# A change to a kernel

A Trainium2 kernel in raw Bass. Each change is traced through the code before it is run; then its result is given, and at the end why.

## The inputs

The reference program's inputs, by name, type and shape:

~~~text
x: float32 [4096, 128]
adj: int32 [4096, 4096]
L0_gnn_w_qkv: float32 [128, 384]
L0_gnn_w_proj: float32 [128, 128]
L0_gnn_b_proj: float32 [128]
L0_gnn_w1: float32 [128, 512]
L0_gnn_b1: float32 [512]
L0_gnn_w2: float32 [512, 128]
L0_gnn_b2: float32 [128]
L0_gnn_g1: float32 [128]
L0_gnn_be1: float32 [128]
L0_gnn_g2: float32 [128]
L0_gnn_be2: float32 [128]
L1_gnn_Wt: float32 [64, 128]
L1_gnn_bt: float32 [64]
L1_gnn_Wa: float32 [1, 64]
L1_gnn_ba: float32 [1]
L1_gnn_Wp: float32 [128, 64]
L1_gnn_bp: float32 [128]
L1_gnn_gamma: float32 [128]
L1_gnn_beta: float32 [128]
~~~

## The kernel

This version passes the check below. Parts that the changes do not touch are left out, as marked.

~~~python
from contextlib import ExitStack
import concourse.bass as bass
from concourse import mybir
F32 = mybir.dt.float32
BF16 = mybir.dt.bfloat16
I32 = mybir.dt.int32
ALU = mybir.AluOpType
ACT = mybir.ActivationFunctionType
AX = mybir.AxisListType
ds = bass.ds
P = 128
D = 128
H, HD = 8, 16
HG = H // 2
CH = 512
SUB = CH // P
VW = HD + 1
RT = 32
FF = 512
HID = 64
# ... lines 21 to 24 left out
EPS = 1e-5
SLOTS = 6
LEAD = 4
MRING = 8
MGROUP = 4
MAHEAD = 4
def gnn_kernel(nc, x, adj, adj_t, wq_rows, wk_rows, wv, w_proj, b_proj, w1, b1, w2, b2, g1, be1, g2, be2,
               Wt, wt_t, bt, Wa, ba, wp2, bp, gamma, beta, out):
    N = x.shape[0]
    NT, NC = N // P, N // CH
    TLS = 2 * NC * NT
# ... lines 36 to 38 left out
    m_dram = nc.dram_tensor("mask_t", (NC, P, NT, CH), BF16).ap()
    a_dram = nc.dram_tensor("attn_t", (NC, P, 2, CH), F32).ap()
    shift_dram = nc.dram_tensor("shift_t", (3 * H, N), BF16).ap()
    with ExitStack() as ctx:
        def sb(name, shape, dt):
            return ctx.enter_context(nc.sbuf_tensor(name, shape, dt))
        def sem(name):
            return ctx.enter_context(nc.semaphore(name))
# ... lines 47 to 50 left out
        m01 = sb("m01", [P, MRING, CH], BF16)
        acc_sb = sb("acc_sb", [P, 2, CH], F32)
        tail_words = sb("tail_words", [P, 3840], F32)
        q_shift = sb("q_shift", [P, 2, N], BF16)
# ... lines 55 to 61 left out
        cols = sb("cols", [P, 16], F32)
        small = sb("small", [P, 8, 16], F32)
        flag = sb("flag", [P, 2], I32)
        ps = ctx.enter_context(nc.psum_tensor("ps", [P, 8, CH], F32))
        k_pack = kq[:, 0:4 * N].rearrange("p (g i n) -> p g i n", g=2, i=2)
        q_pack = kq[:, 4 * N:10 * N].rearrange("p (g i n) -> p g i n", g=2, i=3)
        edges = kq[:, :].rearrange("p (s t q) -> p s t q", s=5, t=NT // 2)
        bank16 = [ps[:, b, :].bitcast(BF16) for b in range(8)]
        pool_words = probs[:, :, :, :].rearrange("p a b c -> p (a b c)")
# ... lines 71 to 119 left out
        scored = sem("scored")
        premasked = sem("premasked")
        opened = sem("opened")
# ... lines 123 to 125 left out
        acc_copied = [sem("acc_copied0"), sem("acc_copied1")]
        acc_stored = sem("acc_stored")
        def taker(*areas):
            at = [0, 0]
            def take(*shape):
                n = 1
                for s in shape:
                    n *= s
                if at[1] + n > areas[at[0]].shape[1]:
                    at[0], at[1] = at[0] + 1, 0
                    assert at[0] < len(areas)
                words = areas[at[0]]
                at[1] += n
                assert at[1] <= words.shape[1]
                v = words[:, at[1] - n:at[1]]
                return v.rearrange("p (a b) -> p a b", b=shape[-1]) if len(shape) > 1 else v
# ... lines 142 to 149 stand in the diff
        bproj_r, b2_r, bp_r, gamma_r, beta_r = lb(D), lb(D), lb(D), lb(D), lb(D)
        bt_r, wa_r, ba_r = lb(HID + 1), lb(HID), lb(1)
# ... lines 152 to 168 stand in the diff
        NM = FF // P
        HALF = NT // 2
        ERING = 5
        B_FF, B_OUT, B_ACC, B_TURN, B_HID, B_PROJ = 0, 2, 3, 5, 6, 7
        tail_in = sem("tail_in")
        acc_in = [sem("acc_in0"), sem("acc_in1")]
        wa_made, wa_copied, bt_step = sem("wa_made"), sem("wa_copied"), sem("bt_step")
# ... lines 176 to 178 left out
        projected = sem("projected")
# ... lines 180 to 185 stand in the diff
        hid_done, hid_made, hsum_made = sem("hid_done"), sem("hid_made"), sem("hsum_made")
        h_hi_made, h_rest_made, h_mid_made, h_lo_made = (sem("h_hi_made"), sem("h_rest_made"), sem("h_mid_made"),
                                                         sem("h_lo_made"))
        hsum_zeroed = sem("hsum_zeroed")
        edges_in = [sem(f"edges_in{u}") for u in range(ERING)]
        edges_used = sem("edges_used")
# ... lines 192 to 205 stand in the diff
                sp.wait_ge(xb_made, c - 1)
# ... lines 207 to 218 stand in the diff
                             (wa_c[0:HID, :], Wa.rearrange("a b -> b a"))):
                sp.dma_start(dst, src).then_inc(tail_in, 16)
            for r, v in ((bproj_r, b_proj), (b2_r, b2), (bp_r, bp), (gamma_r, gamma), (beta_r, beta),
                         (bt_r[:, 0:HID], bt), (wa_r, Wa.rearrange("a b -> (a b)")), (ba_r, ba)):
                sp.dma_start(r, v.rearrange("(a n) -> a n", a=1).to_broadcast([P, v.shape[0]])).then_inc(tail_in, 16)
# ... lines 224 to 227 left out
                sp.dma_start(dst, src.rearrange("(p a) -> p a", a=1)).then_inc(tail_in, 16)
# ... lines 229 to 266 stand in the diff
                pool.wait_ge(x2_made, c + 1)
                nc.gpsimd.tensor_tensor(x2_sb[:, c * SUB:(c + 1) * SUB, :], x2, per_row(bp_r), ALU.add)\
                    .then_inc(x2b_made, 1)
            def hidden_sum(c):
                pool.wait_ge(hid_made, c + 1)
                if c == 0:
                    pool.wait_ge(hsum_zeroed, 1)
                else:
# ... lines 275 to 283 stand in the diff
                x2_bias(i)
                if i + 1 < NC:
                    x1_bias(i + 1)
                if i + 2 < NC:
                    input_bias(i + 2)
                if i >= 1:
# ... lines 290 to 311 stand in the diff
                    act.wait_ge(projected, c)
                nc.scalar.activation(attT, ps[:, B_TURN, :], ACT.Copy).then_inc(attT_made, 1)
# ... lines 314 to 325 left out
            def turned_x2(c):
# ... lines 327 to 329 left out
                nc.scalar.activation(x2T, ps[:, B_HID, :], ACT.Copy).then_inc(x2T_made, 1)
            def hidden_high(c):
                act.wait_ge(hid_made, c + 1)
                nc.scalar.activation(h3[:, c * SUB:(c + 1) * SUB, 0:HID], hid[:, :, 0:HID], ACT.Copy)\
                    .then_inc(h_hi_made, 1)
            def hidden_middle(c):
                act.wait_ge(h_rest_made, c + 1)
# ... lines 337 to 342 stand in the diff
                gelu(i, 1)
# ... lines 344 to 358 left out
            hidden_middle(NC - 1)
# ... lines 360 to 385 stand in the diff
            dve.wait_ge(bt_step, 1)
            nc.vector.tensor_reduce(bt_r[:, HID:HID + 1], small[:, 0:4, :], AX.XY, ALU.add).then_inc(bt_step, 1)
            dve.wait_ge(bt_step, 2)
            nc.vector.tensor_tensor(bt_r[:, HID:HID + 1], bt_r[:, HID:HID + 1], ba_r, ALU.add).then_inc(bt_step, 1)
            def normalise_att(c):
# ... lines 391 to 395 left out
                nc.vector.reciprocal(rl.rearrange("p (a h) -> p a h", h=HG),
                                     t[:, :, :, :, HD].rearrange("p g s h -> p (g s) h")).then_inc(rl_made, 1)
# ... lines 398 to 407 left out
            def first_sum(c):
                dve.wait_ge(projected, c + 1)
                dve.wait_ge(xb_made, c + 1)
# ... lines 411 to 427 stand in the diff
                    dve.wait_ge(h2_turned, c)
                for s in range(SUB):
                    last = nc.vector.tensor_scalar(h2[:, s, :], x1[:, s, :], mv2[:, s, 0:1],
                                                   rstd2[:, s:s + 1], ALU.subtract, ALU.mult)
                last.then_inc(h2_made, 1)
            def second_sum(c):
# ... lines 434 to 438 left out
                nc.vector.tensor_tensor(x2, by_tile(B_OUT), x1b, ALU.add).then_inc(x2_made, 1)
# ... lines 440 to 447 left out
            def hidden_parts(c):
                at = slice(c * SUB, (c + 1) * SUB)
# ... lines 450 to 455 left out
            def hidden_low(c):
                at = slice(c * SUB, (c + 1) * SUB)
                dve.wait_ge(h_mid_made, c + 1)
# ... lines 459 to 467 stand in the diff
                if i + 1 < NC:
                    first_sum(i + 1)
                    normalise_x1(i + 1)
# ... lines 471 to 483 left out
            nc.vector.tensor_tensor(e1, s_row, mx, ALU.subtract)
            nc.vector.tensor_scalar(e0, mx, -1.0, NEG, ALU.mult, ALU.add).then_inc(row_step, 1)
# ... lines 486 to 502 stand in the diff
                                               op0=ALU.mult, op1=ALU.add).then_inc(den_step, 1)
                dve.wait_ge(den_step, 4 * j + 2)
                nc.vector.reciprocal(den, den).then_inc(den_step, 1)
                dve.wait_ge(den_step, 4 * j + 3)
# ... lines 507 to 552 stand in the diff
                                                   acc[c % 2][:, g, s * P:(s + 1) * P], identf[:, :])
                last.then_inc(acc_turned, 1)
            def turn_att(c):
# ... lines 556 to 558 left out
                for s in range(SUB):
                    last = nc.tensor.transpose(ps[:, B_TURN, s * P:(s + 1) * P],
                                               att[:, s * H:(s + 1) * H, :].rearrange("p h d -> p (h d)"),
                                               identf[:, :])
                last.then_inc(att_turned, 1)
            def project(c):
# ... lines 565 to 572 stand in the diff
                pe.wait_ge(h2_made, c + 1)
# ... lines 574 to 577 left out
            def turn_x2(c):
                pe.wait_ge(x2_made, c + 1)
                if c >= 1:
                    pe.wait_ge(hid_made, c)
                else:
                    pe.wait_ge(wa_copied, 1)
                for s in range(SUB):
                    last = nc.tensor.transpose(ps[:, B_HID, s * P:(s + 1) * P], x2[:, s, :], identf[:, :])
                last.then_inc(x2_turned, 1)
# ... lines 587 to 603 left out
            def hidden(c):
                pe.wait_ge(x2T_made, c + 1)
                for s in range(SUB):
# ... lines 607 to 615 stand in the diff
                ff1(i, (0, 1))
# ... lines 617 to 626 left out
                if i + 1 < NC:
# ... lines 628 to 652 stand in the diff
                pe.wait_ge(x2_made, NC)
                for s in range(SUB):
# ... lines 655 to 694 stand in the diff
        def gm_part(n):
            gm_used[0] += n
            return pool_words[:, gm_used[0] - n:gm_used[0]]
# ... lines 698 to 790 left out
        def phase_end(eng, n):
            eng.drain().then_inc(phase, 1)
            eng.wait_ge(phase, 5 * n)
# ... lines 794 to 798 left out
        def _(sp):
# ... lines 800 to 804 left out
            def store_mask(G):
                sp.wait_ge(mask_made, MGROUP * (G + 1))
                c, t, at = G * MGROUP // NT, G * MGROUP % NT, (G % 2) * MGROUP
                sp.dma_start(m_dram[c, :, t:t + MGROUP, :], m01[:, at:at + MGROUP, :])\
                    .then_inc(mask_stored[G % 2], 16)
            def store_acc(c):
                for g in range(2):
                    sp.wait_ge(acc_copied[g], c + 1)
                    sp.dma_start(a_dram[c, :, g, :], acc_sb[:, g, :]).then_inc(acc_stored, 16)
# ... lines 814 to 818 left out
            for k, v in enumerate((g1, be1)):
                sp.dma_start(cols[:, k:k + 1], v.rearrange("(p a) -> p a", a=1)).then_inc(params_in, 16)
# ... lines 821 to 828 left out
            for G in range(GROUPS):
                store_mask(G)
                if G + 2 < GROUPS:
# ... lines 832 to 844 stand in the diff
            nc.gpsimd.memset(ident[:, :], 0.0)
# ... lines 846 to 853 left out
            nc.gpsimd.memset(cols[:, 9:10], EPS).then_inc(ident_zeroed, 1)
# ... lines 855 to 859 left out
            def root(j):
                at = slice(j * SUB, j * SUB + SUB)
                pool.wait_ge(var_made, j + 1)
                nc.gpsimd.tensor_scalar(rstd[:, at], mv[:, at, 1], EPS, None, ALU.add).then_inc(eps_added, 1)
# ... lines 864 to 866 left out
            def squares(j):
                at = slice(j * CH, j * CH + CH)
# ... lines 869 to 874 left out
            def low_part(j):
                at = slice(j * CH, j * CH + CH)
# ... lines 877 to 879 left out
            def make_mask(X):
                G = X // MGROUP
# ... lines 882 to 901 left out
            def post_mask(k):
                pr = probs[:, k % SLOTS, 0, 0:CH]
                pool.wait_ge(opened, k + 1)
                pool.wait_ge(mask_made, k // 2 + 1)
                nc.gpsimd.tensor_tensor(pr, pr, m01[:, (k // 2) % MRING, :], ALU.mult).then_inc(postmasked, 1)
            for k in range(TLS):
# ... lines 908 to 914 stand in the diff
            act.wait_ge(params_in, 80)
            def norm_turned(j):
# ... lines 917 to 919 left out
                nc.scalar.activation(hT[:, j % 2, :], ps[:, j % 2, :], ACT.Identity, bias=cols[:, 1:2],
                                     scale=cols[:, 0:1]).then_inc(hT_made, 1)
            def high_parts(j):
                at = slice(j * CH, j * CH + CH)
                for i in range(4):
# ... lines 925 to 929 left out
                    nc.scalar.activation(hi, ps[:, 2 + i, :], ACT.Copy).then_inc(hi_made, 1)
            def middle_parts(j):
                at = slice(j * CH, j * CH + CH)
# ... lines 933 to 950 left out
            def exp_direct(k):
                act.wait_ge(scored, k + 1)
                if k >= SLOTS:
                    act.wait_ge(pv_done, k - SLOTS + 1)
                nc.scalar.activation(probs[:, k % SLOTS, 0, 0:CH], ps[:, bank(k, 0), :], ACT.Exp, scale=UNIT)\
                    .then_inc(opened, 1)
            def exp_rest(k):
                pr = probs[:, k % SLOTS, :, :].rearrange("p a n -> p (a n)")[:, CH:HG * CH]
                act.wait_ge(premasked, 2 * k + 2)
                nc.scalar.activation(pr, pr, ACT.Exp, scale=UNIT).then_inc(exped, 1)
            for k in range(TLS + 1):
                if k < TLS:
# ... lines 963 to 969 stand in the diff
            def statistics(j):
# ... lines 971 to 987 left out
            def rests(j):
                at = slice(j * CH, j * CH + CH)
# ... lines 990 to 998 left out
            def low_parts(j):
                at = slice(j * CH, j * CH + CH)
# ... lines 1001 to 1045 left out
            def pre_mask(k, hh, n):
                b = bank(k, hh)
                dve.wait_ge(scored, k + 1)
# ... lines 1049 to 1053 left out
                nc.vector.scalar_tensor_tensor(out=pr, in0=m.to_broadcast([P, n, CH]), scalar=1.0,
                                               in1=ps[:, b:b + n, :], op0=ALU.subtract, op1=ALU.add)\
                    .then_inc(premasked, 1)
            def copy_acc(c, g):
                dve.wait_ge(pv_done, 2 * NT * (c + 1) - 1 + g)
                if c > 0:
                    dve.wait_ge(acc_stored, 32 * c)
                nc.vector.tensor_copy(acc_sb[:, g, :], ps[:, 6 + g, :]).then_inc(acc_copied[g], 1)
            for k in range(TLS):
                pre_mask(k, 1, 1)
                done = k - LEAD - 1 - 2 * NT + 2
# ... lines 1065 to 1074 stand in the diff
            def turn_x(j):
                pe.wait_ge(xn_made, j + 1)
# ... lines 1077 to 1095 left out
            def sum_squares(j):
                for i in range(4):
                    pe.wait_ge(sq_made, 4 * j + i + 1)
                    for s in range(SUB):
                        at = i * NT + j * SUB + s
# ... lines 1101 to 1123 left out
            def scores(k, shifted):
                c, t, g = k // (2 * NT), k % (2 * NT) // 2, k % 2
                keys, queries = slice(t * P, (t + 1) * P), slice(c * CH, (c + 1) * CH)
                if shifted:
                    pe.wait_ge(mask_made, k // 2 + 1)
                if k > 0:
                    pe.wait_ge(opened, k)
                    pe.wait_ge(premasked, 2 * k - 1)
                if shifted:
                    for hh in range(HG):
                        nc.tensor.matmul(ps[:, bank(k, hh), :], big_i[:, :], m01[:, (k // 2) % MRING, :],
                                         start=True, stop=False)
                        nc.tensor.matmul(ps[:, bank(k, hh), :], ones_b[rows(hh), :], low_big[rows(hh), :],
                                         start=False, stop=False)
                    for hh in range(HG):
                        nc.tensor.matmul(ps[:, bank(k, hh), :], ones_b[rows(hh), :], q_shift[rows(hh), g, queries],
                                         start=False, stop=False)
                for i in range(3):
                    for hh in range(HG):
                        last = nc.tensor.matmul(ps[:, bank(k, hh), :], k_pack[rows(hh), g, i % 2, keys],
                                                q_pack[rows(hh), g, i, queries],
                                                start=i == 0 and not shifted, stop=i == 2)
                last.then_inc(scored, 1)
            def products(k):
                c, t, g = k // (2 * NT), k % (2 * NT) // 2, k % 2
                if t == 0 and c > 0:
                    pe.wait_ge(acc_copied[g], c)
                pe.wait_ge(exped, k + 1)
                pe.wait_ge(postmasked, k + 1)
                for hh in range(HG):
                    h = g * HG + hh
                    last = nc.tensor.matmul(ps[RT * hh:RT * hh + VW, 6 + g, :],
                                            v_sb[:, t, h * VW:(h + 1) * VW],
                                            probs[:, k % SLOTS, hh // 2, (hh % 2) * CH:(hh % 2 + 1) * CH],
# ... lines 1158 to 1166 stand in the diff
            too_large = pe.value_load(flag[0:1, 0:1], min_val=0, max_val=1)
            with pe.If(too_large > 0):
# ... lines 1169 to 1176 stand in the diff
def kernel(**inputs):
# ... lines 1178 to 1184 left out
    for at, name in enumerate(("wq_rows", "wk_rows")):
# ... lines 1186 to 1198 left out
~~~

## The check

Each version is built for the chip and then run in the instruction-level simulator with its race detector on. The run must end, and the outputs must be finite and agree with the reference within bounds. A version can fail by a data race, a semaphore race, a deadlock, NaN or inf, wrong values, a read of memory that it has not written, or a refusal by the build. The simulator fills memory that was never written with NaN and refuses most reads of bytes that still belong to an earlier tile. The race detector takes semaphore waits and drains, with what follows from them, as order. Queue order serves between TensorE's matmuls and transposes, except in the row-tile case below; on another engine it does not order a compute instruction's write after an earlier compute instruction's read, whatever the distance. It also counts as data races, when nothing orders them, two engines on one PSUM bank and 32-partition quadrant, reads included; two matmuls from different row tiles of one tiling mode into one bank and quadrant; and two Pool instructions in which different Q7 cores both read or both write the same 16 partitions, the cores being counted from each operand's start partition. A wait on an engine's compute instruction covers its earlier compute instructions. Most reads of SBUF or PSUM bytes last written under another tensor's name are refused, padding included.

## Change 1, to the kernel above

~~~diff
--- before.py
+++ after.py
@@ -142,8 +142,9 @@
             return take
         v_words = v_sb[:, :, :].rearrange("p t k -> p (t k)")
         adj_words = adj_in[:, :, :, :].rearrange("p a t q -> p (a t q)").bitcast(F32)
-        m_words = m01[:, :, :].rearrange("p s q -> p (s q)").bitcast(F32)
-        wb = taker(pool_words, v_words, adj_words, m_words)
+        q_words = q_shift[:, :, :].rearrange("p g n -> p (g n)").bitcast(F32)
+        eb = taker(adj_words, q_words)
+        wb = taker(pool_words, v_words)
         lb = taker(tail_words)
         w1_sb, w2_sb, wp_sb, wp2_sb = lb(FF), lb(FF // P, D), lb(D), lb(D)
         wt_aug, wt_raw, wa_c = lb(HID + 2), lb(D), lb(1)
@@ -152,17 +153,17 @@
         b1_c, g2_c, be2_c = lb(FF // P), lb(1), lb(1)
         x2_sb = wb(NT, D)
         h3 = wb(NT * 96).bitcast(BF16).rearrange("p (t k) -> p t k", k=3 * HID)
-        acc, xr, xb = [lb(2, CH), wb(2, CH)], [lb(SUB, D), wb(SUB, D)], [wb(SUB, D), wb(SUB, D)]
-        att, attT, x1 = wb(SUB * H, HD), wb(CH), wb(SUB, D)
-        ff = wb(FF // P, CH)
-        h2, h2T, x2 = wb(SUB, D), wb(CH), wb(SUB, D)
-        x1b, x2T = wb(SUB, D), wb(CH)
-        hid, rest_h, hsum = wb(SUB, HID + 1), wb(SUB, HID), wb(SUB, HID)
+        acc, xr, xb = [lb(2, CH), eb(2, CH)], [lb(SUB, D), eb(SUB, D)], [eb(SUB, D), eb(SUB, D)]
+        att, attT, x1 = eb(SUB * H, HD), eb(CH), eb(SUB, D)
+        x1b, h2, h2T = eb(SUB, D), eb(SUB, D), eb(CH)
+        ff, hsum, onesf = eb(FF // P, CH), eb(SUB, HID), eb(P)
+        bn2, mv2, rl, rstd2 = eb(SUB, 6), eb(SUB, 2), eb(2 * SUB * HG), eb(SUB)
+        x2, x2T = wb(SUB, D), wb(CH)
+        hid, rest_h = wb(SUB, HID + 1), wb(SUB, HID)
         s_row, e1, e0, mx = wb(NT), wb(NT), wb(NT), wb(NT)
         b_sb, deg_sb, s_sb = wb(CH), wb(CH), wb(CH)
         x2c, y, y_out = wb(SUB, D), wb(SUB, D), wb(SUB, D)
-        csT, csum_w, onesf = wb(P), wb(D), wb(P)
-        bn2, mv2, rl, rstd2 = wb(SUB, 6), wb(SUB, 2), wb(2 * SUB * HG), wb(SUB)
+        csT, csum_w = wb(P), wb(D)
         ybn, ymv, yrs = wb(SUB, 6), wb(SUB, 2), wb(SUB)
         den, aw, ew = wb(SUB), wb(SUB), wb(SUB)
         BANK_A, BANK_B, BANK_D = (0, 3), (1, 4), (5, 7)
@@ -180,6 +181,7 @@
         xb_made = sem("xb_made")
         x1_made, bn2_made, mv2_made = sem("x1_made"), sem("bn2_made"), sem("mv2_made")
         eps2_added, rstd2_made, x1b_made = sem("eps2_added"), sem("rstd2_made"), sem("x1b_made")
+        warmed = sem("warmed")
         h2_made, h2_turned, h2T_made = sem("h2_made"), sem("h2_turned"), sem("h2T_made")
         ff1_done, gelu_made, ff2_done = sem("ff1_done"), sem("gelu_made"), sem("ff2_done")
         x2_made, x2b_made, x2_turned, x2T_made = sem("x2_made"), sem("x2b_made"), sem("x2_turned"), sem("x2T_made")
@@ -192,14 +194,18 @@
         row_step, e_made = sem("row_step"), sem("e_made")
         cs_done, cs_copied, csw_done, csw_made = sem("cs_done"), sem("cs_copied"), sem("csw_done"), sem("csw_made")
         b_copied, deg_copied, s_made = sem("b_copied"), sem("deg_copied"), sem("s_made")
+        deg_summed, low_summed, deg_done = sem("deg_summed"), sem("low_summed"), sem("deg_done")
         y_done = sem("y_done")
-        den_step, x2c_made, y_step, yr_step, y_normed = (sem("den_step"), sem("x2c_made"), sem("y_step"),
-                                                         sem("yr_step"), sem("y_normed"))
-        scaled, out_made, out_stored = sem("scaled"), sem("out_made"), sem("out_stored")
+        den_step, x2c_made, y_step, scaled = sem("den_step"), sem("x2c_made"), sem("y_step"), sem("scaled")
+        yr_added, yr_made = sem("yr_added"), sem("yr_made")
+        out_made, out_stored = sem("out_made"), sem("out_stored")
+        turns = [0, 2, 1] + list(range(3, 2 * NC))
         def per_row(v, n=D):
             return v.rearrange("p (a d) -> p a d", a=1).to_broadcast([P, SUB, n])
         def by_tile(b, n=D):
             return ps[:, b, 0:SUB * n].rearrange("p (s d) -> p s d", s=SUB)
+        def proj_bank(c):
+            return B_PROJ if c > 0 else B_FF + 1
         def load_sums(sp, c):
             if c >= 2:
                 sp.wait_ge(acc_turned, c - 1)
@@ -207,12 +213,12 @@
             sp.dma_start(acc[c % 2][:, :, :], a_dram[c, :, :, :]).then_inc(acc_in[c % 2], 16)
             sp.dma_start(xr[c % 2][:, :, :], x[c * CH:(c + 1) * CH, :].rearrange("(s p) d -> p s d", p=P))\
                 .then_inc(acc_in[c % 2], 16)
-        def load_edges(sp, n):
-            if n >= ERING:
-                sp.wait_ge(edges_used, n - ERING + 1)
-            j, half = n // 2, n % 2
-            sp.dma_start(edges[:, n % ERING, :, :], m_dram[j, :, half * HALF:(half + 1) * HALF, :])\
-                .then_inc(edges_in[n % ERING], 16)
+        def load_edges(sp, i):
+            if i >= ERING:
+                sp.wait_ge(edges_used, i - ERING + 1)
+            j, half = turns[i] // 2, turns[i] % 2
+            sp.dma_start(edges[:, i % ERING, :, :], m_dram[j, :, half * HALF:(half + 1) * HALF, :])\
+                .then_inc(edges_in[i % ERING], 16)
         def tail_parameters(sp):
             for dst, src in ((w1_sb, w1), (w2_sb[:, :, :], w2.rearrange("(m p) d -> p m d", p=P)),
                              (wp_sb, w_proj), (wp2_sb, wp2), (wt_aug[:, 0:HID], wt_t), (wt_raw[0:HID, :], Wt),
@@ -229,38 +235,40 @@
         N_TAIL_IN = 16 * (17 + NM)
         def tail_sync(sp):
             load_sums(sp, 1)
+            sp.wait_ge(scored, TLS)
             load_edges(sp, 0)
+            for g in range(2):
+                sp.wait_ge(acc_copied[g], NC)
+                sp.dma_start(a_dram[NC - 1, :, g, :], acc_sb[:, g, :]).then_inc(acc_stored, 16)
             load_sums(sp, 2)
             load_edges(sp, 1)
             for n in range(2, ERING):
                 load_sums(sp, n + 1)
                 load_edges(sp, n)
             for c in range(ERING + 1, NC):
+                if c == NC - 1:
+                    sp.wait_ge(acc_stored, 32 * NC)
                 load_sums(sp, c)
             for n in range(ERING, 2 * NC):
                 load_edges(sp, n)
-            sp.wait_ge(out_stored, 16 * NC)
+            sp.wait_ge(out_stored, 32 * NC)
         def tail_gpsimd(pool):
             pool.wait_ge(tail_in, N_TAIL_IN)
-            nc.gpsimd.memset(onesf, 1.0)
-            nc.gpsimd.memset(hsum, 0.0).then_inc(hsum_zeroed, 1)
+            pool.wait_ge(scored, TLS)
             def input_bias(c):
                 pool.wait_ge(acc_in[c % 2], 32 * (c // 2) + 32)
                 if c >= 2:
                     pool.wait_ge(x1_made, c - 1)
                 nc.gpsimd.tensor_tensor(xb[c % 2], xr[c % 2], per_row(bproj_r), ALU.add).then_inc(xb_made, 1)
             def root(c):
-                pool.wait_ge(mv2_made, c + 1)
-                if c >= 1:
-                    pool.wait_ge(h2_made, c)
-                nc.gpsimd.tensor_tensor(rstd2, mv2[:, :, 1], cols[:, 9:10].to_broadcast([P, SUB]), ALU.add)\
-                    .then_inc(eps2_added, 1)
                 pool.wait_ge(eps2_added, c + 1)
                 nc.gpsimd.tensor_tensor(rstd2, rstd2, cols[:, 8:9].to_broadcast([P, SUB]), ALU.pow)\
                     .then_inc(rstd2_made, 1)
             def x1_bias(c):
                 pool.wait_ge(x1_made, c + 1)
-                if c >= 1:
+                if c == 0:
+                    pool.wait_ge(h2_made, 1)
+                else:
                     pool.wait_ge(x2_made, c)
                 nc.gpsimd.tensor_tensor(x1b, x1, per_row(b2_r), ALU.add).then_inc(x1b_made, 1)
             def x2_bias(c):
@@ -275,9 +283,11 @@
                     pool.wait_ge(hsum_made, c)
                 nc.gpsimd.tensor_tensor(hsum, hsum, hid[:, :, 0:HID], ALU.add).then_inc(hsum_made, 1)
             input_bias(0)
+            nc.gpsimd.memset(onesf, 1.0)
+            nc.gpsimd.memset(hsum, 0.0).then_inc(hsum_zeroed, 1)
+            input_bias(1)
             root(0)
             x1_bias(0)
-            input_bias(1)
             for i in range(NC):
                 if i + 1 < NC:
                     root(i + 1)
@@ -290,22 +300,14 @@
                     hidden_sum(i - 1)
             hidden_sum(NC - 1)
             for j in range(NC):
-                pool.wait_ge(y_step, 3 * j + 3)
-                nc.gpsimd.tensor_tensor(yrs, ymv[:, :, 1], cols[:, 9:10].to_broadcast([P, SUB]), ALU.add)\
-                    .then_inc(yr_step, 1)
-                pool.wait_ge(yr_step, 2 * j + 1)
-                nc.gpsimd.tensor_tensor(yrs, yrs, cols[:, 8:9].to_broadcast([P, SUB]), ALU.pow)\
-                    .then_inc(yr_step, 1)
-                pool.wait_ge(y_normed, j + 1)
-                if j > 0:
-                    pool.wait_ge(out_stored, 16 * j)
-                nc.gpsimd.tensor_tensor(y_out, y, per_row(gamma_r), ALU.mult).then_inc(scaled, 1)
-                pool.wait_ge(scaled, j + 1)
-                nc.gpsimd.tensor_tensor(y_out, y_out, per_row(beta_r), ALU.add).then_inc(out_made, 1)
+                for u in range(2):
+                    at = slice(2 * u, 2 * u + 2)
+                    pool.wait_ge(yr_added, 2 * j + u + 1)
+                    nc.gpsimd.tensor_tensor(yrs[:, at], yrs[:, at], cols[:, 8:9].to_broadcast([P, 2]), ALU.pow)\
+                        .then_inc(yr_made, 1)
         def tail_scalar(act):
             act.wait_ge(tail_in, N_TAIL_IN)
-            act.wait_ge(wa_made, 1)
-            nc.scalar.activation(wt_aug[:, HID:HID + 1], ps[:, B_HID, 0:1], ACT.Copy).then_inc(wa_copied, 1)
+            nc.scalar.activation(small[:, 7, 0:1], cols[:, 9:10], ACT.Gelu_apprx_tanh).then_inc(warmed, 1)
             def turned_att(c):
                 act.wait_ge(att_turned, c + 1)
                 if c >= 1:
@@ -337,6 +339,8 @@
                 nc.scalar.activation(h3[:, c * SUB:(c + 1) * SUB, HID:2 * HID], rest_h, ACT.Copy)\
                     .then_inc(h_mid_made, 1)
             turned_att(0)
+            act.wait_ge(wa_made, 1)
+            nc.scalar.activation(wt_aug[:, HID:HID + 1], ps[:, B_HID, 0:1], ACT.Copy).then_inc(wa_copied, 1)
             turned_h2(0)
             for i in range(NC):
                 gelu(i, 0)
@@ -360,26 +364,34 @@
             act.wait_ge(row_step, 2)
             nc.scalar.activation(e1, e1, ACT.Exp)
             nc.scalar.activation(e0, e0, ACT.Exp).then_inc(e_made, 1)
-            act.wait_ge(cs_done, 1)
-            nc.scalar.activation(csT[0:HID, :], ps[0:HID, B_OUT, 0:P], ACT.Copy).then_inc(cs_copied, 1)
-            act.wait_ge(csw_done, 1)
-            nc.scalar.activation(csum_w, ps[:, B_OUT, P:2 * P], ACT.Copy).then_inc(csw_made, 1)
+            def neighbours(j):
+                act.wait_ge(deg_summed, j + 1)
+                if j > 0:
+                    act.wait_ge(deg_done, j)
+                nc.scalar.activation(deg_sb, ps[:, BANK_D[j % 2], :], ACT.Copy).then_inc(deg_copied, 1)
+            def low_sums(j):
+                act.wait_ge(low_summed, j + 1)
+                if j > 0:
+                    act.wait_ge(s_made, 2 * j)
+                nc.scalar.activation(b_sb, ps[:, BANK_B[j % 2], :], ACT.Copy).then_inc(b_copied, 1)
             def store(j):
-                act.wait_ge(out_made, j + 1)
-                act.dma_start(out[j * CH:(j + 1) * CH, :].rearrange("(s p) d -> p s d", p=P), y_out)\
-                    .then_inc(out_stored, 16)
+                for u in range(2):
+                    at = j * CH + u * CH // 2
+                    act.wait_ge(out_made, 2 * j + u + 1)
+                    act.dma_start(out[at:at + CH // 2, :].rearrange("(s p) d -> p s d", p=P),
+                                  y_out[:, 2 * u:2 * u + 2, :]).then_inc(out_stored, 16)
             for j in range(NC):
-                act.wait_ge(edges_used, 2 * j + 2)
-                if j > 0:
-                    act.wait_ge(s_made, j)
-                nc.scalar.activation(b_sb, ps[:, BANK_B[j % 2], :], ACT.Copy).then_inc(b_copied, 1)
-                if j > 0:
-                    act.wait_ge(y_done, j)
-                nc.scalar.activation(deg_sb, ps[:, BANK_D[j % 2], :], ACT.Copy).then_inc(deg_copied, 1)
-                if j > 0:
+                neighbours(j)
+                low_sums(j)
+                if j == 0:
+                    act.wait_ge(cs_done, 1)
+                    nc.scalar.activation(csT[0:HID, :], ps[0:HID, B_OUT, 0:P], ACT.Copy).then_inc(cs_copied, 1)
+                    act.wait_ge(csw_done, 1)
+                    nc.scalar.activation(csum_w, ps[:, B_OUT, P:2 * P], ACT.Copy).then_inc(csw_made, 1)
+                else:
                     store(j - 1)
             store(NC - 1)
-        def tail_vector(dve):
+        def tail_vector(dve, copy_acc):
             dve.wait_ge(tail_in, N_TAIL_IN)
             nc.vector.tensor_tensor(small[:, 0:4, :].rearrange("p a b -> p (a b)"), bt_r[:, 0:HID], wa_r, ALU.mult)\
                 .then_inc(bt_step, 1)
@@ -411,17 +423,19 @@
                 if c >= 1:
                     dve.wait_ge(x1b_made, c)
                     dve.wait_ge(h2_made, c)
-                nc.vector.tensor_tensor(x1, by_tile(B_PROJ), xb[c % 2], ALU.add).then_inc(x1_made, 1)
+                nc.vector.tensor_tensor(x1, by_tile(proj_bank(c)), xb[c % 2], ALU.add).then_inc(x1_made, 1)
                 dve.wait_ge(x1_made, c + 1)
                 for s in range(SUB):
                     last = nc.vector.bn_stats(bn2[:, s, :], x1[:, s, :])
                 last.then_inc(bn2_made, 1)
                 dve.wait_ge(bn2_made, c + 1)
-                if c >= 1:
-                    dve.wait_ge(rstd2_made, c)
                 for s in range(SUB):
                     last = nc.vector.bn_aggr(mv2[:, s, :], bn2[:, s, :])
                 last.then_inc(mv2_made, 1)
+                dve.wait_ge(mv2_made, c + 1)
+                if c >= 1:
+                    dve.wait_ge(h2_made, c)
+                nc.vector.tensor_scalar(rstd2, mv2[:, :, 1], EPS, None, ALU.add).then_inc(eps2_added, 1)
             def normalise_x1(c):
                 dve.wait_ge(rstd2_made, c + 1)
                 if c >= 1:
@@ -459,9 +473,11 @@
                 nc.vector.tensor_tensor(h3[:, at, 2 * HID:3 * HID], rest_h, h3[:, at, HID:2 * HID],
                                         ALU.subtract).then_inc(h_lo_made, 1)
             normalise_att(0)
+            for g in range(2):
+                copy_acc(NC - 1, g)
             first_sum(0)
+            normalise_x1(0)
             normalise_att(1)
-            normalise_x1(0)
             for i in range(NC):
                 if i >= 2:
                     hidden_low(i - 2)
@@ -486,17 +502,20 @@
             dve.wait_ge(e_made, 1)
             nc.vector.tensor_tensor(e1, e1, e0, ALU.subtract).then_inc(row_step, 1)
             dve.wait_ge(row_step, 3)
-            dve.wait_ge(csw_made, 1)
             def add_parts(j):
-                dve.wait_ge(b_copied, j + 1)
-                if j > 0:
-                    dve.wait_ge(y_done, j)
-                nc.vector.tensor_tensor(s_sb, ps[:, BANK_A[j % 2], :], b_sb, ALU.add).then_inc(s_made, 1)
+                for u in range(2):
+                    at = slice(u * CH // 2, (u + 1) * CH // 2)
+                    dve.wait_ge(b_copied, j + 1)
+                    dve.wait_ge(edges_used, turns.index(2 * j + 1) + 1)
+                    if j > 0:
+                        dve.wait_ge(y_done, 2 * j - 1 + u)
+                    nc.vector.tensor_tensor(s_sb[:, at], ps[:, BANK_A[j % 2], at], b_sb[:, at], ALU.add)\
+                        .then_inc(s_made, 1)
             def weights(j):
                 at = slice(j * SUB, (j + 1) * SUB)
-                dve.wait_ge(y_done, j + 1)
+                dve.wait_ge(deg_done, j + 1)
                 if j > 0:
-                    dve.wait_ge(y_step, 3 * j)
+                    dve.wait_ge(y_step, 6 * j)
                 nc.vector.tensor_tensor(den, ps[:, B_HID, 0:SUB], e1[:, at], ALU.mult).then_inc(den_step, 1)
                 dve.wait_ge(den_step, 4 * j + 1)
                 nc.vector.scalar_tensor_tensor(out=den, in0=e0[:, at], scalar=float(N), in1=den,
@@ -507,46 +526,61 @@
                 nc.vector.tensor_tensor(ew, e0[:, at], den, ALU.mult)
                 nc.vector.tensor_tensor(aw, e1[:, at], den, ALU.mult).then_inc(den_step, 1)
                 dve.wait_ge(den_step, 4 * j + 4)
+                if j == 0:
+                    dve.wait_ge(csw_made, 1)
                 for s in range(SUB):
                     last = nc.vector.scalar_tensor_tensor(out=x2c[:, s, :], in0=csum_w, scalar=ew[:, s:s + 1],
                                                           in1=x2_sb[:, j * SUB + s, :], op0=ALU.mult, op1=ALU.add)
                 last.then_inc(x2c_made, 1)
-            def residual(j):
+            def residual(j, u):
                 dve.wait_ge(x2c_made, j + 1)
+                dve.wait_ge(y_done, 2 * j + u + 1)
                 if j > 0:
-                    dve.wait_ge(scaled, j)
-                for s in range(SUB):
+                    dve.wait_ge(out_made, 2 * j - 1 + u)
+                for s in range(2 * u, 2 * u + 2):
                     last = nc.vector.scalar_tensor_tensor(out=y[:, s, :], in0=ps[:, B_OUT, s * D:(s + 1) * D],
                                                           scalar=aw[:, s:s + 1], in1=x2c[:, s, :],
                                                           op0=ALU.mult, op1=ALU.add)
                 last.then_inc(y_step, 1)
-                dve.wait_ge(y_step, 3 * j + 1)
-                for s in range(SUB):
+                dve.wait_ge(y_step, 6 * j + 3 * u + 1)
+                for s in range(2 * u, 2 * u + 2):
                     last = nc.vector.bn_stats(ybn[:, s, :], y[:, s, :])
                 last.then_inc(y_step, 1)
-                dve.wait_ge(y_step, 3 * j + 2)
-                for s in range(SUB):
+                dve.wait_ge(y_step, 6 * j + 3 * u + 2)
+                for s in range(2 * u, 2 * u + 2):
                     last = nc.vector.bn_aggr(ymv[:, s, :], ybn[:, s, :])
                 last.then_inc(y_step, 1)
-            def finish(j):
-                dve.wait_ge(yr_step, 2 * j + 2)
-                for s in range(SUB):
-                    last = nc.vector.tensor_scalar(y[:, s, :], y[:, s, :], ymv[:, s, 0:1], yrs[:, s:s + 1],
-                                                   ALU.subtract, ALU.mult)
-                last.then_inc(y_normed, 1)
+            def finish(j, u):
+                dve.wait_ge(y_step, 6 * j + 3 * u + 3)
+                at = slice(2 * u, 2 * u + 2)
+                nc.vector.tensor_scalar(yrs[:, at], ymv[:, at, 1], EPS, None, ALU.add).then_inc(yr_added, 1)
+                for s in range(2 * u, 2 * u + 2):
+                    last = nc.vector.scalar_tensor_tensor(out=y[:, s, :], in0=y[:, s, :], scalar=ymv[:, s, 0:1],
+                                                          in1=gamma_r, op0=ALU.subtract, op1=ALU.mult)
+                last.then_inc(scaled, 1)
+                dve.wait_ge(scaled, 2 * j + u + 1)
+                dve.wait_ge(yr_made, 2 * j + u + 1)
+                if j > 0:
+                    dve.wait_ge(out_stored, 32 * j)
+                for s in range(2 * u, 2 * u + 2):
+                    last = nc.vector.scalar_tensor_tensor(out=y_out[:, s, :], in0=y[:, s, :], scalar=yrs[:, s:s + 1],
+                                                          in1=beta_r, op0=ALU.mult, op1=ALU.add)
+                last.then_inc(out_made, 1)
             for j in range(NC):
+                weights(j)
                 add_parts(j)
-                weights(j)
-                residual(j)
-                finish(j)
-        def tail_tensor(pe):
+                for u in range(2):
+                    residual(j, u)
+                    finish(j, u)
+        def tail_tensor(pe, products):
             pe.wait_ge(tail_in, N_TAIL_IN)
-            nc.tensor.matmul(ps[:, B_HID, 0:1], wt_raw[0:HID, :], wa_c[0:HID, :], start=True, stop=True)\
-                .then_inc(wa_made, 1)
             def turn_acc(c):
                 pe.wait_ge(acc_in[c % 2], 32 * (c // 2) + 32)
                 if c >= 1:
                     pe.wait_ge(att_made, c)
+                else:
+                    pe.wait_ge(opened, TLS)
+                    pe.wait_ge(premasked, 2 * TLS)
                 for g in range(2):
                     for s in range(SUB):
                         last = nc.tensor.transpose(ps[:, B_ACC + g, s * P:(s + 1) * P],
@@ -565,8 +599,10 @@
                 pe.wait_ge(attT_made, c + 1)
                 if c >= 1:
                     pe.wait_ge(x1_made, c)
-                for s in range(SUB):
-                    last = nc.tensor.matmul(ps[:, B_PROJ, s * D:(s + 1) * D], attT[:, s * P:(s + 1) * P],
+                if c == 1:
+                    pe.wait_ge(acc_copied[1], NC)
+                for s in range(SUB):
+                    last = nc.tensor.matmul(ps[:, proj_bank(c), s * D:(s + 1) * D], attT[:, s * P:(s + 1) * P],
                                             wp_sb, start=True, stop=True)
                 last.then_inc(projected, 1)
             def turn_h2(c):
@@ -607,9 +643,16 @@
                     last = nc.tensor.matmul(ps[:, B_HID, s * (HID + 1):(s + 1) * (HID + 1)],
                                             x2T[:, s * P:(s + 1) * P], wt_aug[:, 0:HID + 1], start=True, stop=True)
                 last.then_inc(hid_done, 1)
+            products(TLS - 4)
             turn_acc(0)
+            products(TLS - 3)
+            products(TLS - 2)
             turn_att(0)
+            products(TLS - 1)
             project(0)
+            pe.wait_ge(acc_copied[0], NC)
+            nc.tensor.matmul(ps[:, B_HID, 0:1], wt_raw[0:HID, :], wa_c[0:HID, :], start=True, stop=True)\
+                .then_inc(wa_made, 1)
             turn_acc(1)
             turn_h2(0)
             for i in range(NC):
@@ -628,25 +671,37 @@
                     turn_h2(i + 1)
                 if i >= 1:
                     hidden(i - 1)
-            def sums_high(n):
+            def degrees(i):
+                n = turns[i]
                 j, half = n // 2, n % 2
-                pe.wait_ge(edges_in[n % ERING], 16 * (n // ERING + 1))
+                pe.wait_ge(edges_in[i % ERING], 16 * (i // ERING + 1))
                 if half == 0 and j >= 2:
-                    pe.wait_ge(s_made, j - 1)
                     pe.wait_ge(deg_copied, j - 1)
-                for t in range(half * HALF, (half + 1) * HALF):
-                    nc.tensor.matmul(ps[:, BANK_A[j % 2], :], h3[:, t, 0:2 * HID], edges[:, n % ERING, t % HALF, :],
-                                     start=t == 0, stop=t == NT - 1)
-            def sums_low(n):
-                j, half = n // 2, n % 2
-                for t in range(half * HALF, (half + 1) * HALF):
-                    r = (t % 2) * HID
-                    nc.tensor.matmul(ps[r:r + HID, BANK_B[j % 2], :], h3[:, t, 2 * HID:3 * HID],
-                                     edges[:, n % ERING, t % HALF, :], start=t < 2, stop=t >= NT - 2)
                 for t in range(half * HALF, (half + 1) * HALF):
                     r = (t % 4) * RT
                     last = nc.tensor.matmul(ps[r:r + RT, BANK_D[j % 2], :], one_col[:, :],
-                                            edges[:, n % ERING, t % HALF, :], start=t < 4, stop=t >= NT - 4)
+                                            edges[:, i % ERING, t % HALF, :], start=t < 4, stop=t >= NT - 4)
+                if half == 1:
+                    last.then_inc(deg_summed, 1)
+            def sums_low(i):
+                n = turns[i]
+                j, half = n // 2, n % 2
+                if half == 0 and j >= 2:
+                    pe.wait_ge(b_copied, j - 1)
+                for t in range(half * HALF, (half + 1) * HALF):
+                    r = (t % 2) * HID
+                    last = nc.tensor.matmul(ps[r:r + HID, BANK_B[j % 2], :], h3[:, t, 2 * HID:3 * HID],
+                                            edges[:, i % ERING, t % HALF, :], start=t < 2, stop=t >= NT - 2)
+                if half == 1:
+                    last.then_inc(low_summed, 1)
+            def sums_high(i):
+                n = turns[i]
+                j, half = n // 2, n % 2
+                if half == 0 and j >= 2:
+                    pe.wait_ge(s_made, 2 * j - 2)
+                for t in range(half * HALF, (half + 1) * HALF):
+                    last = nc.tensor.matmul(ps[:, BANK_A[j % 2], :], h3[:, t, 0:2 * HID],
+                                            edges[:, i % ERING, t % HALF, :], start=t == 0, stop=t == NT - 1)
                 last.then_inc(edges_used, 1)
             def column_sums():
                 pe.wait_ge(hsum_made, NC)
@@ -655,40 +710,61 @@
                     last = nc.tensor.matmul(ps[0:HID, B_OUT, 0:P], hsum[:, s, :], onesf,
                                             start=s == 0, stop=s == SUB - 1)
                 last.then_inc(cs_done, 1)
+            def project_columns():
                 pe.wait_ge(cs_copied, 1)
                 nc.tensor.matmul(ps[:, B_OUT, P:2 * P], csT[0:HID, :], wp2_sb[0:HID, :], start=True, stop=True)\
                     .then_inc(csw_done, 1)
+            def project_degrees(j):
+                pe.wait_ge(deg_copied, j + 1)
+                if j > 0:
+                    pe.wait_ge(den_step, 4 * j)
+                for s in range(SUB):
+                    last = nc.tensor.matmul(ps[:, B_HID, s:s + 1], deg_sb[:, s * P:(s + 1) * P], onesf[:, 0:1],
+                                            start=True, stop=True)
+                last.then_inc(deg_done, 1)
             def project_sums(j):
-                pe.wait_ge(s_made, j + 1)
-                pe.wait_ge(deg_copied, j + 1)
-                if j == 0:
-                    pe.wait_ge(csw_made, 1)
-                else:
-                    pe.wait_ge(y_step, 3 * j - 2)
-                    pe.wait_ge(den_step, 4 * j)
-                for s in range(SUB):
-                    nc.tensor.matmul(ps[:, B_HID, s:s + 1], deg_sb[:, s * P:(s + 1) * P], onesf[:, 0:1],
-                                     start=True, stop=True)
-                for s in range(SUB):
-                    last = nc.tensor.matmul(ps[:, B_OUT, s * D:(s + 1) * D], s_sb[:, s * P:(s + 1) * P], wp2_sb,
-                                            start=True, stop=True)
-                last.then_inc(y_done, 1)
+                for u in range(2):
+                    pe.wait_ge(s_made, 2 * j + u + 1)
+                    if j == 0:
+                        pe.wait_ge(csw_made, 1)
+                    else:
+                        pe.wait_ge(y_step, 6 * j - 5 + 3 * u)
+                    for s in range(2 * u, 2 * u + 2):
+                        last = nc.tensor.matmul(ps[:, B_OUT, s * D:(s + 1) * D], s_sb[:, s * P:(s + 1) * P], wp2_sb,
+                                                start=True, stop=True)
+                    last.then_inc(y_done, 1)
             pe.wait_ge(h_lo_made, NC // 2)
             pe.wait_ge(gelu_made, NM * NC)
+            pe.wait_ge(x1_made, NC)
+            degrees(0)
+            sums_low(0)
+            turn_x2(NC - 1)
             sums_high(0)
-            turn_x2(NC - 1)
-            sums_low(0)
             hidden(NC - 1)
+            degrees(1)
+            sums_low(1)
+            sums_high(1)
             pe.wait_ge(h_lo_made, NC)
-            sums_high(1)
-            sums_low(1)
+            degrees(2)
+            sums_low(2)
             column_sums()
-            for j in range(1, NC):
-                sums_high(2 * j)
+            project_degrees(0)
+            sums_high(2)
+            project_columns()
+            degrees(3)
+            sums_low(3)
+            project_sums(0)
+            project_degrees(1)
+            sums_high(3)
+            for j in range(2, NC):
+                degrees(2 * j)
                 sums_low(2 * j)
                 project_sums(j - 1)
+                sums_high(2 * j)
+                degrees(2 * j + 1)
+                sums_low(2 * j + 1)
+                project_degrees(j)
                 sums_high(2 * j + 1)
-                sums_low(2 * j + 1)
             project_sums(NC - 1)
         block = ctx.enter_context(nc.Block())
         gm_used = [0]
@@ -832,13 +908,11 @@
                     load_adj(G + 2)
                 if G >= per_chunk and G % per_chunk == 1:
                     store_acc(G // per_chunk - 1)
-            load_sums(sp, 0)
-            store_acc(NC - 1)
-            sp.wait_ge(acc_stored, 32 * NC)
             for u in range(2):
                 sp.wait_ge(mask_stored[u], 16 * (GROUPS // 2))
                 sp.wait_ge(adj_loaded[u], 16 * (GROUPS // 2))
-            phase_end(sp, 2)
+            sp.wait_ge(acc_stored, 32 * (NC - 1))
+            load_sums(sp, 0)
             tail_sync(sp)
         @block.gpsimd
         def _(pool):
@@ -908,7 +982,6 @@
                 if k % 2 == 0 and k // 2 + MAHEAD < TILES:
                     make_mask(k // 2 + MAHEAD)
                 post_mask(k)
-            phase_end(pool, 2)
             tail_gpsimd(pool)
         @block.scalar
         def _(act):
@@ -963,7 +1036,6 @@
                     exp_direct(k)
                 if k > 0:
                     exp_rest(k - 1)
-            phase_end(act, 2)
             tail_scalar(act)
         @block.vector
         def _(dve):
@@ -1065,10 +1137,7 @@
                 if done >= 0 and done % (2 * NT) < 2:
                     copy_acc(done // (2 * NT), done % (2 * NT))
                 pre_mask(k, 2, 2)
-            for g in range(2):
-                copy_acc(NC - 1, g)
-            phase_end(dve, 2)
-            tail_vector(dve)
+            tail_vector(dve, copy_acc)
         @block.tensor
         def _(pe):
             pe.wait_ge(const_made, 1)
@@ -1158,9 +1227,8 @@
                                             start=t == 0, stop=t == NT - 1)
                 last.then_inc(pv_done, 1)
             def attention(shifted):
-                for k in range(TLS + LEAD):
-                    if k < TLS:
-                        scores(k, shifted)
+                for k in range(TLS):
+                    scores(k, shifted)
                     if k >= LEAD:
                         products(k - LEAD)
             clear()
@@ -1169,8 +1237,7 @@
                 attention(True)
             with pe.Else():
                 attention(False)
-            phase_end(pe, 2)
-            tail_tensor(pe)
+            tail_tensor(pe, products)
 _INS = ["x", "adj", "adj_t", "wq_rows", "wk_rows", "wv", "L0_gnn_w_proj", "L0_gnn_b_proj", "L0_gnn_w1", "L0_gnn_b1",
         "L0_gnn_w2", "L0_gnn_b2", "L0_gnn_g1", "L0_gnn_be1", "L0_gnn_g2", "L0_gnn_be2", "L1_gnn_Wt", "wt_t",
         "L1_gnn_bt", "L1_gnn_Wa", "L1_gnn_ba", "wp2", "L1_gnn_bp", "L1_gnn_gamma", "L1_gnn_beta"]
~~~

### Trace

**1. Hunks in order.**
- Areas: `eb` over `adj_words, q_words`, `wb` cut to `pool_words, v_words`; `m_words` gone. Many tail tiles move to `eb`.
- Semaphores: `warmed`, `deg_summed`, `low_summed`, `deg_done`, `yr_added`, `yr_made` added; `turns` and `proj_bank` new; `load_edges` indexed through `turns`.
- SP tail: the last `acc_sb` store moves inside it; `out_stored` counts 32 per chunk.
- Pool: `scored` wait; eps add moved to DVE; output scaling moved to DVE; only the powers stay.
- ACT: Gelu warm-up into `small[:, 7, 0:1]`; `wa` copy later; `neighbours`, `low_sums`, half stores.
- DVE: `copy_acc(NC-1)` in the tail; `add_parts`, `residual`, `finish` by halves `u`.
- PE: last four `products` in the tail; `degrees`, `sums_low`, `sums_high`, `project_degrees`; `project_sums` by halves in bank `B_OUT` = 2.
- All `phase_end(…, 2)` calls removed.

**2. Space.** `edges` splits 10N columns into 5 slots of NT/2 tiles of 512 = 1280·NT = 10N, so any N suits. The `eb` total is 1024 + 3·512 + 3·512 + 3·512 + 2048 + 256 + 128 + 24 + 8 + 32 + 4 = 8132 words. `adj_in` is declared in left-out lines; `q_shift` holds N words. With N = 4096 (NT = 32, NC = 8, TLS = 512) and a 4096-word `adj_in`, `x1` ends exactly at 4096 and the rest takes 4036 words of `q_words`. `wb` then takes 12212 words, and six slots of 4·512 in `probs` are 12288. The sums fit so closely that N = 4096 is the evident size. The numbers below use it.

**3. Do early tail writes hit live attention data?** The `eb` tiles in `adj_in`: SP issues `load_sums(sp, 1)` only after every `store_mask`, each behind `mask_made`, so the mask readers are past; Pool, PE and DVE get there through `acc_in`. The body of `make_mask` is left out. The `q_shift` tiles: DVE's `rl` follows `pre_mask(511)`, which holds `dve.wait_ge(scored, k + 1)`; Pool has `pool.wait_ge(scored, TLS)`. `edges` over `kq`: `sp.wait_ge(scored, TLS)` stands before `load_edges(sp, 0)`. The `wb` tiles over `probs`: `x2` comes after `copy_acc(NC - 1, 1)`, which waits `pv_done` 512. Closed by these lines.

**4. PSUM at the seam.** `turn_acc(0)` writes banks 3 and 4 after `pe.wait_ge(opened, TLS)` and `pe.wait_ge(premasked, 2 * TLS)`, so no score bank is still read. `turn_att(0)` writes 5, and `project(0)` writes bank 1 by `proj_bank`. Bank 6 takes `wa` only after `acc_copied[0]` reaches NC, and bank 7 takes `project(1)` only after `acc_copied[1]` does. Sound.

**5. Does the seam hang?** PE: `products(508)`, `turn_acc(0)`, `products(509)`, `products(510)`, `turn_att(0)`, `products(511)`. DVE: `normalise_att(0)` needs only `acc_turned` 1; then `copy_acc(7, 0)` waits `pv_done` 511 and `acc_stored` 224, which seven stores at G = 9, 17, …, 57 supply. `turn_att(0)` needs `att_made`, already given. ACT's `turned_att(0)` precedes its wait on `wa_made`, and `wa` follows `project(0)`. SP's wait on `acc_copied` comes after `load_sums` 0 and 1. No cycle appears.

**6. LayerNorm order on Pool.** `input_bias(1)` now precedes `root(0)` and needs `acc_in[1]` = 32, loaded early. `x1_bias(0)` waits `h2_made` 1, made after `rstd2_made` 1 from `root(0)`. This runs through.

**7. Edge sums.** `turns` = 0, 2, 1, 3, 4, …. i = 0: chunk 0 half 0; i = 1: chunk 1 half 0; i = 2: chunk 0 half 1. Chunk 1 uses banks 7, 4, 3, free through `pe.wait_ge(x1_made, NC)`. `add_parts(0)` waits `turns.index(1) + 1` = 3, which is `sums_high(2)`; `add_parts(1)` waits 4. For j = 2, `degrees(4)` waits `deg_copied` 1, `sums_low(4)` waits `b_copied` 1, and `sums_high(4)` waits `s_made` 2. The last chunk follows the same formulae. The counts agree.

**8. `project_sums` against `residual` in bank 2.** PE for j = 0:
`pe.wait_ge(s_made, 2 * j + u + 1)`; u = 0 waits 1, writes columns 0:256 of `ps[:, B_OUT]`, increments `y_done` to 1. Then u = 1 waits `s_made` 2 and writes columns 256:512 of the same bank.
DVE for j = 0: both halves of `add_parts(0)` are issued, then `residual(0, 0)` with `dve.wait_ge(y_done, 2 * j + u + 1)` = 1, and it reads `ps[:, B_OUT, s * D:(s + 1) * D]` for s = 0, 1.
Does anything order that read against PE's u = 1 matmuls? PE's waits there are `s_made` 2, from an instruction before the read on DVE, and `csw_made` 1. The DVE wait of 1 covers only the first half. Nothing orders them.

**9. Does a later j close it?** For j = 1 the u = 0 half waits `s_made` 3, an instruction after `residual(0, 1)` on DVE, so the previous chunk's reads are covered. For u = 1, PE waits `y_step` 6·1 − 5 + 3 = 4 and `s_made` 4, both earlier than `residual(1, 0)`. The same pair is open in every chunk through j = 7. The columns are disjoint, but the Trainium skill's PSUM page says a TensorE write and a VectorE read of one bank and quadrant collide even at disjoint columns and should be guarded by bank and quadrant. All 128 partitions take part on both sides. The earlier text had a single `y_done` per chunk, after all four column blocks.

**10. Rest of the output loop.** `finish(1, 0)` waits `out_stored` 32; ACT's `store(0)` follows `low_sums(1)`, which needs `s_made` 2 and `low_summed` 2, both available. `weights(2)` waits `deg_done` 3, and `project_degrees(2)` follows `project_sums(1)`, whose needs come from `add_parts(1)`. No hang. The operands of `scalar_tensor_tensor` in `finish` are all in SBUF. Whether other engines still use `small[:, 7, 0:1]` lies in left-out lines.

**11. Weighing.** No earlier hang, space fault or stale read was found. The open pair in step 8 exists on every schedule: PE's second-half writes to bank 2 are unordered with DVE's first-half reads of it. The forecast is a data race by PSUM bank conflict, first met at `residual(0, 0)`.

Verdict before the run: it fails with a data race (chance of passing: 6 in 100).

### Result

The version failed with a data race.

~~~text
PsumBankConflict: PSUM bank conflict (core 0): DVE READ(ps) and the earlier PE WRITE(ps) both use PSUM bank 2, partitions 0-31, and nothing orders them: the earlier instruction is PE instruction #8996 and engine DVE is only synchronized with PE instructions through #8994.
Prior Instruction I-40545 :  PE Matmult out=[dt.float32@ps_set+1408:[[4096, 128], [1, 128]]] in=[dt.float32@tail_words_set+1152:[[3840, 128], [1, 128]], dt.float32@probs_set+10244:[[12288, 128], [1, 128]]] start_tensor_calc=True stop_tensor_calc=True tile_size=(128, 128) tile_position=(0, 0)  update:S[y_done]++1
Current Instruction I-11594 : DVE TensorScalarPtr wait:S[y_done]>=1 out=[dt.float32@probs_set+10884:[[12288, 128], [1, 128]]] in=[dt.float32@ps_set+1024:[[4096, 128], [1, 128]], dt.float32@probs_set+12204:[[12288, 128], [1, 1]], dt.float32@probs_set+10372:[[12288, 128], [1, 128]]] op0=AluOpType.mult reverse0=False op1=AluOpType.add reverse1=False apply_transpose=False is_tensor_scalar_addr=False is_scalar_tensor_tensor=True is_tensor_tensor_scan=False negate_second_output=False 
~~~

## Trying a fix

Step 8 found it. PE #8996, at `ps` offset 1408, is the s = 3 write of `project_sums(0)`; the DVE read at 1024 is s = 0 in `residual(0, 0)`, whose `y_done` wait of 1 reaches only #8994. Both halves must be waited for.

~~~diff
--- before.py
+++ after.py
@@ -535,5 +535,5 @@
             def residual(j, u):
                 dve.wait_ge(x2c_made, j + 1)
-                dve.wait_ge(y_done, 2 * j + u + 1)
+                dve.wait_ge(y_done, 2 * j + 2)
                 if j > 0:
                     dve.wait_ge(out_made, 2 * j - 1 + u)
~~~

Waiting for 2j + 2 puts all four column writes before either read of bank 2. The next chunk's first write waits `s_made` 2j + 3, issued after both reads. PE's second half needs only `s_made` 2j + 2 and `y_step` 6j − 2, both earlier on DVE, so no cycle arises. No count changes. The remaining risk is a fault later in the output loop, hidden by this stop; the printed waits there agree. Chance of passing: 88 in 100.

The patched version passed the check.

The pass confirms that waiting for both halves closes the pair, and that no later fault was hidden behind it in the simulator; the patched version was not run on a chip. The patch cures the fault. It gives up the overlap of the second half's projection with `residual(j, 0)`.

"Both halves must be waited for" is too strong: PE could instead wait `y_step` 6j + 1 before u = 1, which is untested. At j = 0 PE waits `csw_made`, not `y_step` 6j − 2.

## Why change 1 failed

The rule is in the message and the Trainium skill's PSUM page: a TensorE write and a VectorE read of one bank and quadrant that nothing orders can collide, even at disjoint columns. Before the change, one `y_done` per chunk came after all four column blocks, and `weights(j)` waited for it ahead of `residual(j)`. That page reports an error and wrong reads, so a chip is exposed too; this kernel was not run on one.

The trace in hindsight. Step 8 decided it, and step 9 rightly found the pair open in later chunks. The `wb` sum in step 2 agrees with the message: the `probs` row is 12288, with `x2c` at 10372, `y` at 10884 and `aw` at 12204. The 4096-word `adj_in` remains an assumption, since its declaration is left out. Step 5's "needs only `acc_turned` 1" rests on the left-out start of `normalise_att`, and step 3 leaves the body of `make_mask` open. The patched version's pass settles, for the simulator, that the seam, the space and the reordered edge sums, which the patch leaves alone, neither hang nor race.

To carry over. When one completion count is split into halves so that a reader starts early, check whether the producer's second half still writes the same PSUM bank and quadrant with nothing to order it against that read: disjoint columns do not separate TensorE from VectorE.
